# A change to a kernel

A Trainium2 kernel in raw Bass. Each change is traced through the code before it is run; then its result is given, and at the end why.

## The inputs

From the reference program:

~~~python
kernel_name = 'mk_gnn_resnorm_d1_gnn_r32_4e9b6c'
_drawn_inputs = setup_inputs
def setup_inputs(seed: int=0):
    np.random.seed(seed)
    _w = jnp.asarray
    def _rec_inputs():
        import jax
        import jax.numpy as jnp
        _gk = jax.random.key(seed)
        x = -0.000202 + 1 * jax.random.normal(jax.random.fold_in(_gk, 1), (3125, 128), jnp.float32)
        _s = jax.random.randint(jax.random.fold_in(_gk, 2), (25000,), 0, 3125, jnp.int32)
        _d = jax.random.randint(jax.random.fold_in(_gk, 3), (25000,), 0, 3125, jnp.int32)
        _loop = jnp.arange(3125, dtype=jnp.int32)
        src = jnp.concatenate([_s, _d, _loop])
        dst = jnp.concatenate([_d, _s, _loop])
        _o = jnp.argsort(dst, stable=True)
        src = src[_o]
        dst = dst[_o]
        edge_attr_128 = -8.513e-05 + 0.999844 * jax.random.normal(jax.random.fold_in(_gk, 12), (53125, 128), jnp.float32)
        return (x, src, dst, edge_attr_128)
    x, src, dst, edge_attr_128 = _rec_inputs()
    def _L0_gnn_setup():
        import jax, jax.numpy as jnp
        import numpy as np
        N_NODES = 50000
        N_EDGES = 20000
        EMB = 128
        BN_EPS = 1e-05
        key = jax.random.key(seed)
        ks = jax.random.split(key, 8)
        node_feat = jax.random.normal(ks[0], (N_NODES, EMB), dtype=jnp.float32)
        edge_feat = jax.random.normal(ks[1], (N_EDGES, EMB), dtype=jnp.float32)
        src = jax.random.randint(ks[2], (N_EDGES,), 0, N_NODES, dtype=jnp.int64)
        dst = jax.random.randint(ks[3], (N_EDGES,), 0, N_NODES, dtype=jnp.int64)
        eps = jnp.zeros((1,), dtype=jnp.float32)
        W1 = jax.random.normal(ks[4], (EMB, 2 * EMB), dtype=jnp.float32) * (1.0 / np.sqrt(EMB))
        b1 = jnp.zeros((2 * EMB,), dtype=jnp.float32)
        gamma = jnp.ones((2 * EMB,), dtype=jnp.float32)
        beta = jnp.zeros((2 * EMB,), dtype=jnp.float32)
        W2 = jax.random.normal(ks[5], (2 * EMB, EMB), dtype=jnp.float32) * (1.0 / np.sqrt(2 * EMB))
        b2 = jnp.zeros((EMB,), dtype=jnp.float32)
        return {'node_feat': node_feat, 'edge_feat': edge_feat, 'src': src, 'dst': dst, 'eps': eps, 'W1': W1, 'b1': b1, 'gamma': gamma, 'beta': beta, 'W2': W2, 'b2': b2}
    _L0_gnn_all = _L0_gnn_setup()
    _L0_gnn_in = {k: v for k, v in _L0_gnn_all.items() if k in ('eps', 'W1', 'b1', 'gamma', 'beta', 'W2', 'b2')}
    del _L0_gnn_all
    return {'x': x, 'src': src, 'dst': dst, 'edge_attr_128': edge_attr_128, 'L0_gnn_eps': _L0_gnn_in['eps'], 'L0_gnn_W1': _L0_gnn_in['W1'], 'L0_gnn_b1': _L0_gnn_in['b1'], 'L0_gnn_gamma': _L0_gnn_in['gamma'], 'L0_gnn_beta': _L0_gnn_in['beta'], 'L0_gnn_W2': _L0_gnn_in['W2'], 'L0_gnn_b2': _L0_gnn_in['b2']}
def setup_inputs(seed=0):
    import zlib
    import numpy as np
    out = dict(_drawn_inputs(seed))
    spreads = {'L0_gnn_b1': (0.0, 0.1),
     'L0_gnn_gamma': (1.0, 0.2),
     'L0_gnn_beta': (0.0, 0.1),
     'L0_gnn_b2': (0.0, 0.1)}
    factors = {}
    for name, (base, spread) in spreads.items():
        noise = np.random.default_rng([zlib.crc32(name.encode()), seed]).standard_normal(out[name].shape)
        drawn = base * np.exp(spread * noise) if base else spread * noise
        out[name] = jnp.asarray(drawn.astype(out[name].dtype))
    for name, factor in factors.items():
        out[name] = (out[name] * factor).astype(out[name].dtype)
    return out
~~~

## The kernel

This version passes the check below. Parts that the changes do not touch are left out, as marked.

~~~python
from contextlib import ExitStack
import numpy as np
import concourse.bass as bass
from concourse import mybir
ALU = mybir.AluOpType
ACT = mybir.ActivationFunctionType
AX_X = mybir.AxisListType.X
F32 = mybir.dt.float32
F16 = mybir.dt.float16
BF16 = mybir.dt.bfloat16
I32 = mybir.dt.int32
P = 128
BANK = 512
LN_EPS = 1e-5
BN_EPS = 1e-5
ROWS = 2
GROUP = P * ROWS
WIN = 20
# ... lines 19 to 26 stand in the diff
BATCH = 4
BATCHES = 3
CARRY = 8
RING_K = 8
AHEAD = 4
BANKS_C = 3
ACC = 3
SUMS = 5
BANKS_S = 3
LAG = 2
SETTLE = 2
MARGIN = 30
SPARE = 72
# ... lines 40 to 56 stand in the diff
KEEP_FROM = 0
ROUNDS = 16
# ... lines 59 to 72 stand in the diff
    n, d = x.shape
    e = src.shape[0]
    nt, g = -(-n // P), -(-e // GROUP)
    def listed(v):
        return np.pad(v, (0, g * GROUP - e), mode="edge").reshape(g, ROWS, P).transpose(2, 0, 1).reshape(P, g * ROWS)
    rows = np.pad(x, ((0, nt * P - n), (0, 0))).reshape(nt, P, d).transpose(1, 0, 2).reshape(P, nt * d)
    edges = np.pad(edge, ((0, g * GROUP - e), (0, 0))).reshape(g, ROWS, P, d).transpose(2, 0, 1, 3).reshape(P, g * ROWS * d)
    laid = {"x": x, "x_columns": x.T, "x_rows": rows, "src_lists": listed(src), "dst_lists": listed(dst),
            "dst_firsts": dst[::GROUP], "edge_lists": edges}
# ... lines 82 to 84 left out
def gnn_layer(nc, E, x, xt, xp, src, dst, starts, edge, eps, w1, b1, gamma, beta, w2, b2, out):
    N, D = x.shape
# ... lines 87 to 90 left out
    NB = -(-N // BANK)
    G = -(-E // GROUP)
    GL = E - (G - 1) * GROUP
    T = G * ROWS
    GC = GROUPS_C
    NG = G - GC
    F = len(BLOCKS_C)
    ENDS = [sum(BLOCKS_C[:f + 1]) for f in range(F)]
# ... lines 99 to 101 left out
    CNT = 2 * -(-(nominal(GC - 1) + 1 + MARGIN + WIN) // 2)
    SIZES = [hi - lo for lo, hi in zip(STARTS, STARTS[1:] + [CNT])]
# ... lines 104 to 106 left out
    KEYS = NT * WIN
    UNITS = NT * PARTS
    def spans(c_at):
        return [c_at[g - 1] + SETTLE for g in ENDS[:-1]] + [G]
    def share(ready, w):
        for f in range(F - 1):
# ... lines 113 to 116 left out
    def arrange():
        order = [(w + 1) * NG // G > w * NG // G for w in range(G)]
        total = 0
        for _ in range(ROUNDS):
            ready = spans([w for w in range(G) if not order[w]])
            step = (total - GATHER_FIRST) / (NG - 1)
            old, now, m, n, order = order, 0, 0, 0, []
            for w in range(G):
                if total:
                    gathered = n < NG - 1 and (m == GC or now >= GATHER_FIRST + n * step) or w == G - 1
# ... lines 127 to 130 left out
                now += max(own, HITS * (w < HITS_W)) + (u1 - u0) * (SIZES[f] + GAP)
# ... lines 132 to 135 left out
    IN_WINDOW = arrange()
    C_AT = [w for w in range(G) if not IN_WINDOW[w]]
    G_AT = [w for w in range(G) if IN_WINDOW[w]]
    C_OF = {w: m for m, w in enumerate(C_AT)}
    G_OF = {w: n for n, w in enumerate(G_AT)}
    READY = spans(C_AT)
    def units(w):
        return share(READY, w)
    ROW_PIECES = [(t, t + 4) for t in range(0, NT - 5, 4)] + [(NT - 5, NT - 3), (NT - 3, NT - 1), (NT - 1, NT)]
    EARLY = STARTS[-1] // BANK
    KB = -(-GC // CARRY)
    assert D == P and H == HH * P and 0 < GL and GC % 2 == 0 and ENDS[-1] == GC and BANK == 4 * P
    assert KEYS <= BANK and max(SIZES) <= BANK and C_AT[0] == 0 and G_AT[-1] == G - 1 and GC % CHUNK == 0
    assert NG > SLOTS and 4 * (NB - 1) + 1 == NT
    def width(b):
        return min(BANK, N - b * BANK)
    def rows_of(t):
        return NL if t == NT - 1 else P
    out_v = out.rearrange("p (t d) -> p t d", d=D)
    with ExitStack() as ctx:
# ... lines 156 to 160 left out
        at = [0]
        def part(n):
            v = big[:, at[0]:at[0] + n]
            at[0] += n
            assert at[0] <= NT * CNT // 2
# ... lines 166 to 168 left out
        oN = part(NT * D).rearrange("p (t d) -> p t d", d=D)
        hit_all = part(NB * BANK).rearrange("p (b n) -> p b n", b=NB)
        msg = part(ROWS * D).rearrange("p (j d) -> p j d", d=D)
        grow = part(ROWS * D).rearrange("p (j d) -> p j d", d=D)
        iota_n = part(BANK)
        zeros = part(P)
        dcol = part(T)
        rl = part(2 * BANK).rearrange("p (a n) -> p a n", a=2)
        bst = part(HH * NB * 6).rearrange("p (h b s) -> p h b s", h=HH, b=NB)
# ... lines 178 to 186 left out
        LAPS = -(-G // LAP)
        assert E == N * LAP and GROUP % LAP * (LAP - 1) < LAP
        dst_l = corner(0, T).bitcast(I32)
        src_l = corner(1, GC * ROWS).bitcast(I32)
        hi = corner(2, GC * ROWS).bitcast(I32)
        starts_l = corner(3, G).bitcast(I32)
        same = corner(4, GC)
        gap = corner(5, G - 1)
        past = corner(6, GC)
        least_first, most_first = (corner(i, LAPS * LAP)[0:1, :].bitcast(I32) for i in (7, 8))
        strays = corner(9, G)[0:1, :]
        minus = corner(10, P // 2).bitcast(BF16)
        CORNER = next(m for m in range(GC) if nominal(m) + MARGIN + WIN > CNT - SPARE - 2 * (T + 1))
        xN = sb("xN", [P, NT, D])
        xr = sb("xr", [P, NT, D])
        x3_room = sb("x3_room", [P, NT * D // 2])
        x3 = x3_room[:, :].bitcast(BF16).rearrange("p (t d) -> p t d", d=D)
        aggT = sb("aggT", [P, N + WIN])
        w1_sb = sb("w1_sb", [P, H])
        w2_sb = sb("w2_sb", [P, HH, D])
# ... lines 207 to 214 left out
        b2_l = sb("b2_l", [P, D])
# ... lines 216 to 218 left out
        firsts = sb("firsts", [1, G], I32)
# ... lines 220 to 226 left out
        key = sb("key", [P, GC * ROWS, 2], F16)
        lo = sb("lo", [P, GC * ROWS, 2], F16)
        carry = sb("carry", [P, GC], F16)
        srci = sb("srci", [P, NG * ROWS], I32)
        idx = sb("idx", [P, ROWS], I32)
        ebuf = sb("ebuf", [P, CHUNKS, CHUNK, ROWS * D])
        egat = sb("egat", [P, SLOTS, ROWS * D])
        hit_c = sb("hit_c", [P, BATCHES, BATCH * ROWS, WIN_B])
        hit_g = sb("hit_g", [P, BATCHES_G, BATCH * ROWS, WIN_B])
        hit_k = sb("hit_k", [P, RING_K, KEYS_A + KEYS_E], F16)
        hit_l = sb("hit_l", [P, RING_K, ROWS, P], F16)
        hit_n = sb("hit_n", [P, 2, CARRY, NT], F16)
        tick = sb("tick", [P, 2])
# ... lines 240 to 245 stand in the diff
        x_loaded = [sem(f"x_loaded{b}") for b in range(NB)]
        weights_loaded = sem("weights_loaded")
        sources_loaded = sem("sources_loaded")
        eps_loaded = sem("eps_loaded")
        b2_loaded = sem("b2_loaded")
        columns_loaded = [sem(f"columns_loaded{b}") for b in range(NB)]
        iotas_made = sem("iotas_made")
        constants_made = sem("constants_made")
        eps_made = sem("eps_made")
# ... lines 255 to 287 left out
        window_summed = sem("window_summed")
        window_added = sem("window_added")
# ... lines 290 to 293 left out
        block_added = sem("block_added")
# ... lines 295 to 335 left out
        edge_g = edge.rearrange("p (g c) -> p g c", c=ROWS * D)
        def pieces(b):
            return 4 * b, min(4 * b + 4, NT)
        def columns_of(g):
            return max(0, nominal(g) - MARGIN) // BANK, min(N - 1, nominal(g) + MARGIN + WIN) // BANK
        early_g = columns_of(GC)[0]
        T_ORDER = [0] + [b for i in range(NB) for b in (early_g + i, 1 + i) if (b < NB if b >= early_g else b == 1 + i)]
        T_ORDER = list(dict.fromkeys(T_ORDER))
        X_AT = list(ROWS_W)
        T_AT = list(COLUMNS_W)
        SCALE_AT = list(SCALES_W)
        SLOT_AT = list(SLOTS_W)
        CHUNK_AT = [max(CHUNK * (c - CHUNKS) + CHUNK - 1, min(CHUNK * (c - 2), c + 1)) for c in range(2, GC // CHUNK)]
        W_WEIGHTS = 40
        assert len(SLOT_AT) == SLOTS - 2 and len(set(CHUNK_AT)) == len(CHUNK_AT)
        SUM_B = list(SUMMED)
        SPLIT_B = [b for b in range(NB) if b not in SUM_B]
        SPLIT_AT = list(SPLITS_W)
        REST_AT = list(RESTS_W)
        LAST_AT = [w + 2 for w in REST_AT]
        def store_of(w):
            return next(m for m in range(GC) if C_AT[m] >= w)
        assert len(SPLIT_AT) == len(SPLIT_B) and len(REST_AT) == len(SUM_B) and len(T_AT) == len(SCALE_AT) == len(X_AT) - 1 == NB - 1
        STAGES = list(STAGES_G) + [GC]
        def stage_of(g):
            return next(k for k, end in enumerate(STAGES) if g < end)
        assert all(width(b) == BANK for b in SUM_B) and LAST_AT[-1] < READY[1]
        def load_from(g):
# ... lines 364 to 382 stand in the diff
            sp.dma_start(dst_l[:, 0:FIRST * ROWS], dst[:, 0:FIRST * ROWS]).then_inc(first_lists_loaded, 16)
            sp.dma_start(starts_l[:, 0:FIRST], starts_p[:, 0:FIRST]).then_inc(first_lists_loaded, 16)
            def rows_piece(b):
                t0, t1 = pieces(b)
                sp.dma_start(xN[:, t0:t1, :], xp[:, t0 * D:t1 * D].rearrange("p (t d) -> p t d", d=D)).then_inc(x_loaded[b], 16)
            def columns_piece(b):
                v = slice(b * BANK, b * BANK + width(b))
                sp.dma_start(aggT[:, v], xt[:, v]).then_inc(columns_loaded[b], 16)
            def chunk(c):
                sp.dma_start(ebuf[:, c % CHUNKS, :, :],
                             edge_g[:, c * CHUNK:(c + 1) * CHUNK, :]).then_inc(chunk_loaded[c % CHUNKS], 16)
            def slot(n):
                sp.dma_start(egat[:, n % SLOTS, :], edge_g[:, GC + n, :]).then_inc(slot_loaded[n % SLOTS], 16)
            chunk(0)
# ... lines 397 to 405 stand in the diff
                    sp.wait_ge(window_summed, w + 1)
                    rows_piece(X_AT.index(w))
                if w in T_AT:
                    sp.wait_ge(window_summed, w + 1)
                    columns_piece(T_ORDER[1 + T_AT.index(w)])
                if w in SLOT_AT:
                    sp.wait_ge(window_summed, w + 1)
                    slot(2 + SLOT_AT.index(w))
                if w in G_OF:
                    if G_OF[w] + SLOTS < NG:
                        sp.wait_ge(window_summed, w + 1)
                        slot(G_OF[w] + SLOTS)
                elif C_OF[w] in CHUNK_AT:
                    sp.wait_ge(window_summed, w + 1)
                    chunk(2 + CHUNK_AT.index(C_OF[w]))
                if w == W_WEIGHTS:
# ... lines 422 to 426 left out
                    sp.dma_start(b2_l[:, :], b2.unsqueeze(0).to_broadcast([P, D])).then_inc(b2_loaded, 16)
            sp.wait_ge(path_known, 1)
            flag = sp.value_load(wide[0:1, 0:1], min_val=0, max_val=1)
            with sp.If(flag != 0):
                def group(g):
                    sp.dma_start(ebuf[:, 0, 0, :], edge_g[:, g, :]).then_inc(gen_edges_loaded, 16)
                sp.wait_ge(window_summed, G)
                sp.wait_ge(block_multiplied, F)
                sp.dma_start(dst_again, dst).then_inc(gen_lists_loaded, 16)
                sp.dma_start(src_again, src).then_inc(gen_lists_loaded, 16)
                sp.wait_ge(hidden_stored, NB * HH)
                for b in range(NB):
                    v = slice(b * BANK, b * BANK + width(b))
                    sp.dma_start(aggT[:, v], xt[:, v]).then_inc(gen_x_loaded, 16)
                group(0)
                with sp.Fori(1, G) as g:
# ... lines 443 to 454 left out
        def _(pool):
# ... lines 456 to 471 left out
            def gather(to, ix, op=ALU.bypass):
                pool.sem_inc(gather_released, 1)
                return nc.gpsimd.indirect_dma_start(to, None, x[:, :], bass.IndirectOffsetOnAxis(ap=ix, axis=0),
                                                    compute_op=op)
            pool.wait_ge(sources_loaded, 16)
            for n in range(NG):
                k = n % SLOTS
                pool.wait_ge(slot_loaded[k], 16 * (n // SLOTS) + 16)
                for j in range(ROWS):
                    m = n * ROWS + j
                    gather(egat[:, k, j * D:(j + 1) * D], srci[:, m:m + 1], ALU.add).then_inc(slot_gathered[k], 16)
            pool.wait_ge(x_rest_made, len(SPLIT_B))
            pool.wait_ge(x_rest_stored, len(SUM_B))
            pool.wait_ge(block_multiplied, F)
            pool.wait_ge(b2_loaded, 16)
            nc.gpsimd.tensor_tensor(xN[:, :, :], xN[:, :, :], b2_l[:, :].unsqueeze(1).to_broadcast([P, NT, D]),
                                    ALU.add).then_inc(x_b2_added, 1)
            pool.wait_ge(path_known, 1)
            flag = pool.value_load(wide[0:1, 0:1], min_val=0, max_val=1)
            with pool.If(flag != 0):
                nc.gpsimd.iota(iota_n, [[1, BANK]], base=0, channel_multiplier=0,
                               allow_small_or_imprecise_dtypes=True).then_inc(gen_iota_made, 1)
                pool.wait_ge(gen_lists_loaded, 32)
                with pool.Fori(0, G) as g:
                    pool.wait_ge(gen_messages_made, g * 2)
                    nc.gpsimd.tensor_copy(idx[:, 0:ROWS],
                                          src_again[:, bass.ds(g * ROWS, ROWS)]).then_inc(gen_indices_staged, 1)
                    pool.wait_ge(gen_indices_staged, g + 1)
                    for j in range(ROWS):
                        gather(grow[:, j, :], idx[:, j:j + 1]).then_inc(gen_rows_gathered, 16)
                    pool.wait_ge(gen_rows_gathered, g * 32 + 32)
        @block.scalar
        def _(act):
            act.dma_start(src_l[:, 0:FIRST * ROWS], src[:, 0:FIRST * ROWS]).then_inc(first_lists_loaded, 16)
# ... lines 506 to 514 stand in the diff
                v = aggT[:, b * BANK:b * BANK + width(b)]
                nc.scalar.activation(v, v, ACT.Copy, scale=eps_1[:, 1:2]).then_inc(scaled, 1)
            def store(made, stored):
                for n in range(NB * HH):
                    b, h = n // HH, n % HH
                    act.wait_ge(made, n + 1)
                    nc.scalar.activation(hT[:, h, b * BANK:b * BANK + width(b)], ps[:, n % BANKS_C, 0:width(b)],
                                         ACT.Identity, bias=col[:, 0, h:h + 1]).then_inc(stored, 1)
            act.wait_ge(eps_made, 1)
            act.wait_ge(columns_loaded[T_ORDER[0]], 16)
            scale_x(T_ORDER[0], x_scaled)
            for m in range(GC):
                if m == load_from(m):
                    act.wait_ge(lows_made, 2 if m < 2 * LOADS else 6)
# ... lines 529 to 531 left out
                    lows = [nc.snap(r, donate=True, min_val=0, max_val=CNT - WIN) for r in regs]
                for i in range(len(SUM_B)):
                    t0, t1 = pieces(SUM_B[i])
                    if store_of(REST_AT[i]) == m:
                        act.wait_ge(x_rest_summed, i + 1)
                        nc.scalar.activation(xr[:, t0:t1, :], ps[:, ACC + 1, :].rearrange("p (t d) -> p t d", d=D),
                                             ACT.Copy).then_inc(x_rest_stored, 1)
                    if store_of(LAST_AT[i]) == m:
                        act.wait_ge(x_last_summed, i + 1)
                        nc.scalar.activation(x3[:, t0:t1, :], ps[:, ACC + 1, :].rearrange("p (t d) -> p t d", d=D),
                                             ACT.Copy).then_inc(x_last_stored, 1)
                for i in range(1, NB):
                    if store_of(SCALE_AT[i - 1]) == m:
# ... lines 545 to 547 left out
                if m == CORNER:
# ... lines 549 to 552 left out
                nc.scalar.activation(cnt[:, :, bass.ds(lows[m - load_from(m)], WIN)],
                                     ps[:, m % BANKS_C, 0:KEYS].rearrange("p (t n) -> p t n", n=WIN),
# ... lines 555 to 560 left out
            with act.Else():
                store(hidden_made, hidden_stored)
                act.wait_ge(gen_x_loaded, 16 * NB)
                for b in range(NB):
# ... lines 565 to 569 left out
            for b in range(NB):
                hb = hT[:, 0, b * BANK:b * BANK + width(b)]
                nc.scalar.activation(hb, hb, ACT.Relu, scale=scl[:, 0:1], bias=sft[:, 0:1]).then_inc(relu_half0_made, 1)
                if b >= ACT_FROM:
                    hb = hT[:, 1, b * BANK:b * BANK + width(b)]
# ... lines 575 to 581 left out
            def normalise(a):
# ... lines 583 to 585 left out
                for t in range(t0, t1):
                    k = (t - t0) * D
                    nc.scalar.activation(oN[0:r, t, :], ps[0:r, (a + 4) % 8, k:k + D], ACT.Identity,
# ... lines 589 to 596 left out
        def _(pe):
            def fill(bank, n, v=iota_b[:, :]):
                for _ in range(n):
                    nc.tensor.matmul(ps[:, bank, 0:KEYS_B], v[:, 0:P], v[:, 0:KEYS_B], start=True, stop=True,
                                     skip_group_check=True)
            pe.wait_ge(head_filler_made, 1)
            fill(0, FILL_HEAD, hit_k[:, RING_K - 1, :])
            pe.wait_ge(iotas_made, 3)
            def sum_rest(i):
                b = SUM_B[i]
# ... lines 607 to 612 left out
                nc.tensor.matmul(ps[:, ACC + 1, :], ident[:, :], xN[:, t0:t1, :].rearrange("p t d -> p (t d)"),
                                 start=True, stop=False, skip_group_check=True)
                nc.tensor.matmul(ps[:, ACC + 1, :].rearrange("p (t d) -> p t d", d=D), minus, upper(xN[:, t0:t1, :]),
                                 start=False, stop=False, skip_group_check=True).then_inc(x_rest_summed, 1)
            def sum_last(i):
                t0, t1 = pieces(SUM_B[i])
                pe.wait_ge(x_rest_stored, i + 1)
                nc.tensor.matmul(ps[:, ACC + 1, :].rearrange("p (t d) -> p t d", d=D), minus, upper(xr[:, t0:t1, :]),
                                 start=False, stop=True, skip_group_check=True).then_inc(x_last_summed, 1)
            def hidden(n0, n1, complete, made, stored):
                for n in range(n0, n1):
# ... lines 624 to 627 left out
                    nc.tensor.matmul(ps[:, n % BANKS_C, 0:width(b)], w1_sb[:, h * P:(h + 1) * P],
                                     aggT[:, b * BANK:b * BANK + width(b)], start=True,
                                     stop=True).then_inc(made, 1)
            def multiply(f, u0, u1):
                for u in range(u0, u1):
                    t, n = u // PARTS, u % PARTS
                    if f == 0 and u % (4 * PARTS) == 0:
                        if t // 4 in SPLIT_B:
                            pe.wait_ge(x_rest_made, SPLIT_B.index(t // 4) + 1)
                            pe.wait_ge(x_last_made, SPLIT_B.index(t // 4) + 1)
                        else:
                            pe.wait_ge(x_last_stored, SUM_B.index(t // 4) + 1)
                    if u == 0 and f == TEST_F + 1:
                        pe.wait_ge(path_known, 1)
                    if u == 0:
                        pe.wait_ge(counts_stored, ENDS[f])
                        if f >= 2:
                            pe.wait_ge(block_added, f - 1)
                    part_v = x3[:, t, :] if n == 2 else upper((xN, xr)[n][:, t:t + 1, :])[:, 0, :]
                    last = nc.tensor.matmul(ps[:, ACC + f % 2, 0:SIZES[f]], part_v,
                                            cnt[:, t, STARTS[f]:STARTS[f] + SIZES[f]], start=(u == 0),
                                            stop=(u == UNITS - 1), skip_group_check=True)
                    if u == UNITS - 1:
# ... lines 651 to 657 stand in the diff
            def counted(m):
                return ps[:, m % BANKS_C, 0:KEYS].rearrange("p (t n) -> p t n", n=WIN)
            def counts_a(m):
                if m >= BANKS_C:
                    pe.wait_ge(counts_stored, m - BANKS_C + 1)
                fill(m % BANKS_C, next((n for hi, n in FILLS if m < hi), 0))
                pe.wait_ge(key_hits_made, m + 1)
                if m > 0:
                    if (m - 1) % CARRY == 0:
                        pe.wait_ge(carry_hits_made, (m - 1) // CARRY + 1)
                    nc.tensor.matmul(counted(m)[:, :, 0], hit_l[:, (m - 1) % RING_K, 1, :],
                                     hit_n[:, (m - 1) // CARRY % 2, (m - 1) % CARRY, :], start=True, stop=False,
                                     skip_group_check=True)
                nc.tensor.matmul(counted(m)[:, :, 0:WIN_A], hit_l[:, m % RING_K, 0, :],
                                 hit_k[:, m % RING_K, 0:KEYS_A].rearrange("p (t n) -> p t n", n=WIN_A),
                                 start=(m == 0), stop=False, skip_group_check=True)
            def counts_b(m):
                nc.tensor.matmul(counted(m)[:, :, FROM_B:WIN], hit_l[:, m % RING_K, 1, :],
                                 hit_k[:, m % RING_K, KEYS_A:KEYS_A + KEYS_B].rearrange("p (t n) -> p t n", n=WIN_B),
                                 start=False, stop=True, skip_group_check=True).then_inc(counts_made, 1)
            for w in range(G):
# ... lines 679 to 686 stand in the diff
                    if n % BATCH == 0:
                        pe.wait_ge(slot_hits_made, n // BATCH + 1)
                    pe.wait_ge(slot_gathered[k], 32 * (n // SLOTS) + 32)
                    rows_v = egat[:, k, :]
                    hits = hit_g[:, n // BATCH % BATCHES_G, :, :]
                    h = n % BATCH * ROWS
                else:
                    m = C_OF[w]
                    a = m // CHUNK % CHUNKS
                    if m % BATCH == 0:
                        pe.wait_ge(chunk_hits_made, m // BATCH + 1)
                    if m % CHUNK == 0:
                        pe.wait_ge(chunk_loaded[a], 16 * (m // CHUNK // CHUNKS) + 16)
                    rows_v = ebuf[:, a, m % CHUNK, :]
                    hits = hit_c[:, m // BATCH % BATCHES, :, :]
                    h = m % BATCH * ROWS
                edge_sum(w, 0, rows_v, hits[:, h, :])
                if w in REST_AT:
                    sum_rest(REST_AT.index(w))
                if w in LAST_AT:
                    sum_last(LAST_AT.index(w))
                if w in C_OF:
                    counts_a(C_OF[w])
                else:
                    multiply(f, ua, u1)
                edge_sum(w, 1, rows_v, hits[:, h + 1, :])
                if w in C_OF:
                    counts_b(C_OF[w])
                    multiply(f, ua, u1)
                if w == W_WORST:
                    pe.wait_ge(worst_found, 2)
                    pe.wait_ge(block_added, TEST_F)
                    nc.tensor.matmul(ps[:, ACC + (TEST_F + 1) % 2, 0:1], ones[:, :], over[:, TESTS + 1:TESTS + 2],
                                     start=True, stop=True).then_inc(worst_shared, 1)
            multiply(F - 1, 0, UNITS)
            pe.wait_ge(counts_stored, GC)
            pe.wait_ge(weights_loaded, 80)
            hidden(0, NB * HH, sums_complete, hidden_made, hidden_stored)
            def preload(a0, a1):
                for a in range(a0, a1):
                    t0, t1 = ROW_PIECES[a]
                    r = rows_of(t1 - 1)
                    nc.tensor.matmul(ps[0:r, (a + 4) % 8, 0:(t1 - t0) * D], ident[0:r, 0:r],
                                     xN[0:r, t0:t1, :].rearrange("p t d -> p (t d)"), start=True, stop=False,
                                     skip_group_check=True)
            def products():
                for a, (t0, t1) in enumerate(ROW_PIECES):
# ... lines 734 to 736 left out
                    for t in range(t0, t1):
                        r = rows_of(t)
                        k = (t - t0) * P
                        for h in range(HH):
                            last = nc.tensor.matmul(ps[0:r, (a + 4) % 8, k:k + D], hT[:, h, t * P:t * P + r], w2_sb[:, h, :],
                                                    start=False, stop=(h == HH - 1), skip_group_check=True)
                    last.then_inc(rows_made, 1)
# ... lines 744 to 747 left out
            with pe.If(flag == 0):
                pe.wait_ge(hidden_stored, NB * HH)
                preload(4, len(ROW_PIECES))
                products()
            with pe.Else():
                pe.wait_ge(hidden_stored, NB * HH)
# ... lines 754 to 756 left out
                for b in range(NB):
                    last = nc.tensor.matmul(ps[:, b, :], zeros, iota_n, start=True, stop=False,
                                            skip_group_check=True)
                last.then_inc(gen_products_made, 1)
                with pe.Fori(0, G) as g:
                    for j in range(ROWS):
                        pe.wait_ge(gen_hits_made, g * ROWS + j + 1)
                        for b in range(NB):
                            last = nc.tensor.matmul(ps[:, b, :], msg[:, j, :], hit_all[:, b, :], start=False,
                                                    stop=False, skip_group_check=True)
                        last.then_inc(gen_products_made, 1)
                for b in range(NB):
                    last = nc.tensor.matmul(ps[:, b, :], zeros, iota_n, start=False, stop=True,
                                            skip_group_check=True)
                last.then_inc(gen_products_made, 1)
                pe.wait_ge(gen_sums_complete, NB)
                hidden(0, NB * HH, gen_sums_complete, gen_hidden_made, gen_hidden_stored)
                pe.wait_ge(gen_hidden_stored, NB * HH)
# ... lines 775 to 777 left out
        def _(dve):
            nc.vector.memset(hit_k[:, RING_K - 1, :], 1.0).then_inc(head_filler_made, 1)
            nc.vector.memset(epsc[:, 0:1], BN_EPS).then_inc(bounds_made, 1)
            nc.vector.memset(epsc[:, 1:2], LN_EPS).then_inc(bounds_made, 1)
            nc.vector.memset(aggT[:, N:N + WIN], 0.0).then_inc(bounds_made, 1)
            nc.vector.memset(over[:, :], -1.0).then_inc(bounds_made, 1)
            for k, v in enumerate((WIN_A - 1, WIN - 1, WIN, -1, 0, 0, FROM_B)):
                nc.vector.memset(limit[:, k:k + 1], float(v)).then_inc(bounds_made, 1)
            dst_g = dst_l.rearrange("p (g t) -> p g t", t=ROWS)
            src_g = src_l.rearrange("p (g t) -> p g t", t=ROWS)
# ... lines 788 to 801 left out
            def stage_keys(k):
# ... lines 803 to 806 left out
                for t, span in ((0, WIN_A), (1, WIN_B)):
                    nc.vector.scalar_tensor_tensor(out=key_g[:, g0:g1, t, :], in0=hi_g[:, g0:g1, t].unsqueeze(2).to_broadcast([P, n, 2]),
                                                   scalar=float(span), in1=rel_g[:, g0:g1, t].unsqueeze(2).to_broadcast([P, n, 2]),
                                                   op0=ALU.mult, op1=ALU.add).then_inc(key_made, 1)
                nc.vector.scalar_tensor_tensor(out=lo[:, ROWS * g0:ROWS * g1, :],
                                               in0=hi[:, ROWS * g0:ROWS * g1].unsqueeze(2).to_broadcast([P, ROWS * n, 2]),
                                               scalar=float(-P),
                                               in1=src_l[:, ROWS * g0:ROWS * g1].unsqueeze(2).to_broadcast([P, ROWS * n, 2]),
                                               op0=ALU.mult, op1=ALU.add).then_inc(lo_made, 1)
            def stage_carry(k):
# ... lines 817 to 821 left out
                nc.vector.scalar_tensor_tensor(out=carry[:, g0:g1], in0=hi_g[:, g0:g1, 1], scalar=1.0, in1=same[:, g0:g1],
                                               op0=ALU.add, op1=ALU.mult).then_inc(carry_made, 1)
# ... lines 824 to 839 left out
            def find_gaps():
                nc.vector.tensor_tensor(gap, starts_l[:, 1:G], starts_l[:, 0:G - 1], ALU.subtract).then_inc(tests_made, 1)
                dve.wait_ge(tests_made, 5)
                find(2, gap, ALU.max)
            def find_past(t, done):
                dve.wait_ge(tests_made, done)
                nc.vector.tensor_tensor(past, rel_s[:, t, 0:GC], gap[:, 0:GC], ALU.subtract).then_inc(tests_made, 1)
# ... lines 847 to 863 left out
            def hits(r, n, to):
                near = r.rearrange("p (g t) -> p g t", t=ROWS).unsqueeze(3).to_broadcast([P, n, ROWS, WIN_B])
                return nc.vector.tensor_tensor(to[:, 0:n * ROWS, :].rearrange("p (g t) c -> p g t c", t=ROWS),
                                               iota_w[:, :, :].unsqueeze(1).to_broadcast([P, n, ROWS, WIN_B]), near, ALU.is_equal)
            def hits_c(b):
                if b >= BATCHES:
                    dve.wait_ge(window_summed, C_AT[BATCH * (b - BATCHES + 1) - 1] + 1)
                n = min(BATCH, GC - b * BATCH)
                dve.wait_ge(rel_made, stage_of(b * BATCH + n - 1) + 1)
                hits(rel[:, ROWS * b * BATCH:ROWS * (b * BATCH + n)], n, hit_c[:, b % BATCHES, :, :]).then_inc(chunk_hits_made, 1)
            def hits_g(b):
                if b >= BATCHES_G:
                    dve.wait_ge(window_summed, G_AT[BATCH * (b - BATCHES_G + 1) - 1] + 1)
                g = GC + b * BATCH
                n = min(BATCH, G - 1 - g)
                if n:
                    last = hits(rel[:, ROWS * g:ROWS * (g + n)], n, hit_g[:, b % BATCHES_G, :, :])
                if g + BATCH >= G:
                    dve.wait_ge(last_made, 2)
                    last = hits(rel_last[:, :], 1, hit_g[:, b % BATCHES_G, n * ROWS:, :])
                last.then_inc(slot_hits_made, 1)
            def hits_k(m):
                r = m % RING_K
                if m >= RING_K:
                    dve.wait_ge(counts_made, m - RING_K + 3)
                if m in [0] + STAGES[:-1]:
                    dve.wait_ge(key_made, 2 * stage_of(m) + 2)
                    dve.wait_ge(lo_made, stage_of(m) + 1)
                def pairs(v):
                    return v.rearrange("p (n two) -> p n two", two=2)
                keys = key[:, 2 * m:2 * m + 4, :].rearrange("p (g j) two -> p g j two", j=ROWS)
                nc.vector.tensor_tensor(hit_k[:, r:r + 2, 0:KEYS_A].rearrange("p g (n two) -> p g n two", two=2),
                                        pairs(iota_k[:, 0:KEYS_A]).unsqueeze(1).to_broadcast([P, 2, KEYS_A // 2, 2]),
                                        keys[:, :, 0, :].unsqueeze(2).to_broadcast([P, 2, KEYS_A // 2, 2]),
                                        ALU.is_equal).then_inc(first_keys_made, 1)
# ... lines 899 to 908 left out
            def hits_n(b):
                if b >= 2:
                    dve.wait_ge(counts_made, CARRY * (b - 1) + 1)
                n = min(CARRY, GC - b * CARRY)
# ... lines 913 to 922 left out
            def part_3(b):
                t0, t1 = pieces(b)
                v = xr[:, t0:t1, :]
                dve.wait_ge(x_rest_made, SPLIT_B.index(b) + 1)
                nc.vector.tensor_tensor(x3[:, t0:t1, :], v, upper(v), ALU.subtract).then_inc(x_last_made, 1)
            def add_block(f, done):
                dve.wait_ge(block_multiplied, f + 1)
                dve.wait_ge(window_added, done)
                v = aggT[:, STARTS[f]:STARTS[f] + SIZES[f]]
                nc.vector.tensor_tensor(v, v, ps[:, ACC + f % 2, 0:SIZES[f]], ALU.add).then_inc(block_added, 1)
            dve.wait_ge(first_lists_loaded, 48)
            stage_places(0)
            dve.wait_ge(iotas_made, 4)
            hits_c(0)
            stage_keys(0)
            hits_k(0)
            stage_carry(0)
            hits_n(0)
            hits_k(2)
            dve.wait_ge(firsts_loaded, 16)
            dve.wait_ge(bands_made, 2)
            clamp(0, 2 * LOADS, 0)
            for w in range(G + LAG):
                if w >= LAG:
                    v = w - LAG
                    if v in C_OF:
                        g = C_OF[v]
                        n = g - load_from(g)
                        if n == 0:
                            dve.wait_ge(lows_made, 2 if g < 2 * LOADS else 6)
                            regs_c = [dve.alloc_register(f"first_c{g}_{i}") for i in range(load_to(g) - g)]
                            dve.load(regs_c, firsts[0:1, g:g + len(regs_c)])
                            lows_c = [nc.snap(r, donate=True, min_val=0, max_val=N - 1) for r in regs_c]
                        first = lows_c[n]
                    else:
                        g = GC + G_OF[v]
                        n = g % LOADS
                        if n == 0 or G_OF[v] == 0:
                            dve.wait_ge(lows_made, 4 if g - n < CLAMP_G else 6)
                            regs_g = [dve.alloc_register(f"first_g{g}_{i}") for i in range(LOADS)]
                            dve.load(regs_g, firsts[0:1, g - n:g - n + LOADS])
                            lows_g = [nc.snap(r, donate=True, min_val=0, max_val=N - 1) for r in regs_g]
                        first = lows_g[n]
                    b0, b1 = columns_of(g)
                    if v < 4 * NB or b0 != b1:
                        dve.wait_ge(x_scaled, max(T_ORDER.index(b) for b in range(b0, b1 + 1)) + 1)
                    dve.wait_ge(window_summed, v + 1)
# ... lines 970 to 976 stand in the diff
                        hits_k(m + AHEAD)
                    if m % BATCH == 1 and m + BATCH - 1 < GC:
                        hits_c(m // BATCH + 1)
                    if m % CARRY == 2 and m // CARRY + 1 < KB:
                        hits_n(m // CARRY + 1)
                elif w in G_OF and G_OF[w] % BATCH == 1 and G_OF[w] + BATCH - 1 < NG:
                    hits_g(G_OF[w] // BATCH + 1)
                for k in range(1, len(STAGES)):
                    if w == STAGES_W[k - 1]:
# ... lines 986 to 988 left out
                if w == W_IDENT:
# ... lines 990 to 993 left out
                if w == W_LISTS:
                    dve.wait_ge(lists_loaded, 48)
                    nearness(GC, G, rel_gathered_made)
                if w == W_LISTS + 1:
                    dve.wait_ge(rel_gathered_made, 1)
                    hits_g(0)
                if w == W_CLAMP:
                    clamp(GC - GC % LOADS, CLAMP_G, 2)
                if w == W_CLAMPS:
                    clamp(2 * LOADS, G, 4)
                if w in SPLIT_AT:
                    rest(SPLIT_B[SPLIT_AT.index(w)])
                if w - 1 in SPLIT_AT:
                    part_3(SPLIT_B[SPLIT_AT.index(w - 1)])
                if w == W_LAST:
# ... lines 1009 to 1012 left out
                    nc.vector.tensor_tensor(rel_last[:, :], rel[:, T - ROWS:T], pads[:, :], ALU.add).then_inc(last_made, 1)
                if w == W_TESTS:
                    find_first_rows()
                if w == W_TESTS + TEST_STEP:
                    find_second_rows()
                if w == W_TESTS + 2 * TEST_STEP:
                    find_gaps()
                if w == W_TESTS + 3 * TEST_STEP:
                    find_past(0, 6)
                if w == W_TESTS + 4 * TEST_STEP:
                    find_past(1, 8)
                if w == W_TESTS + 5 * TEST_STEP:
                    find_strays()
                if w == W_TESTS + 6 * TEST_STEP:
                    find_worst()
                if w == W_TESTS + 8 * TEST_STEP:
                    nc.vector.memset(cnt[:, :, CNT - SPARE:CNT], 0.0).then_inc(spare_zeroed, 1)
                if w == W_SHARED:
                    dve.wait_ge(worst_shared, 1)
                    nc.vector.tensor_scalar(wide[:, :], ps[:, ACC + (TEST_F + 1) % 2, 0:1], 0.5, None,
# ... lines 1033 to 1042 stand in the diff
                    b, h = n // HH, n % HH
                    dve.wait_ge(stored, n + 1)
                    nc.vector.bn_stats(bst[:, h, b, :],
                                       hT[:, h, b * BANK:b * BANK + width(b)]).then_inc(hidden_stats_made, 1)
            def last_sums():
                add_block(F - 1, G)
                dve.wait_ge(block_added, F)
                nc.vector.memset(tick[:, 0:1], 0.0).then_inc(sums_complete, NB - EARLY)
            dve.wait_ge(path_known, 1)
# ... lines 1052 to 1055 left out
            with dve.Else():
# ... lines 1057 to 1061 left out
                nc.vector.tensor_tensor(dcol[:, T - ROWS:T], dcol[:, T - ROWS:T], pads[:, :],
                                        ALU.add).then_inc(gen_columns_made, 1)
                dve.wait_ge(gen_columns_made, 2)
                dve.wait_ge(gen_iota_made, 1)
                dve.wait_ge(gen_x_scaled, NB)
                with dve.Fori(0, G) as g:
                    dve.wait_ge(gen_edges_loaded, g * 16 + 16)
                    dve.wait_ge(gen_rows_gathered, g * 32 + 32)
                    for j in range(ROWS):
                        dve.wait_ge(gen_products_made, g * ROWS + (j + 1))
                        nc.vector.tensor_tensor(msg[:, j, :], ebuf[:, 0, 0, j * D:(j + 1) * D], grow[:, j, :],
                                                ALU.add).then_inc(gen_messages_made, 1)
                        for b in range(NB):
                            last = nc.vector.tensor_scalar(hit_all[:, b, :], iota_n, float(b * BANK),
                                                           dcol[:, bass.ds(g * ROWS + j, 1)], ALU.add, ALU.is_equal)
                        dve.wait_ge(gen_messages_made, g * ROWS + (j + 1))
                        last.then_inc(gen_hits_made, 1)
                dve.wait_ge(gen_products_made, G * ROWS + 2)
                for b in range(NB):
                    v = aggT[:, b * BANK:b * BANK + width(b)]
                    nc.vector.tensor_tensor(v, v, ps[:, b, 0:width(b)], ALU.add).then_inc(gen_sums_complete, 1)
                hidden_stats(gen_hidden_stored)
            dve.wait_ge(hidden_stats_made, NB * HH)
# ... lines 1085 to 1096 left out
            for b in range(ACT_FROM):
                r = rl[:, b % 2, 0:width(b)]
                hb = hT[:, 1, b * BANK:b * BANK + width(b)]
                if b >= 2:
                    dve.wait_ge(relu_half1_made, b - 1)
                nc.vector.tensor_scalar(r, hb, scl[:, 1:2], sft[:, 1:2], ALU.mult, ALU.add).then_inc(half1_scaled, 1)
                dve.wait_ge(half1_scaled, b + 1)
                nc.vector.tensor_scalar(hb, r, 0.0, None, ALU.max).then_inc(relu_half1_made, 1)
            def stats(a):
# ... lines 1106 to 1108 left out
                for t in range(t0, t1):
                    k = (t - t0) * D
                    nc.vector.bn_stats(lst[0:r, t, :], ps[0:r, (a + 4) % 8, k:k + D]).then_inc(row_stats_made, 1)
# ... lines 1112 to 1133 left out
            for t in range(t0, t1):
                k = (t - t0) * D
                nc.vector.tensor_scalar(oN[:, t, :], ps[:, 2, k:k + D], lrs[:, t:t + 1], lnb[:, t:t + 1],
                                        ALU.mult, ALU.add).then_inc(late_rows_normalised, 1)
            shifts(7)
def kernel(**inputs):
# ... lines 1140 to 1151 left out
    gnn_layer(nc, inputs["src"].shape[0], *args, out)
# ... lines 1153 to 1155 left out
~~~

## The check

Each version is built for the chip and then run in the instruction-level simulator with its race detector on. The run must end, and the outputs must be finite and agree with the reference within bounds. A version can fail by a data race, a semaphore race, a deadlock, NaN or inf, wrong values, a read of memory that it has not written, or a refusal by the build. The simulator fills memory that was never written with NaN and refuses most reads of bytes that still belong to an earlier tile. The race detector takes semaphore waits and drains, with what follows from them, as order. Queue order serves between TensorE's matmuls and transposes, except in the row-tile case below; on another engine it does not order a compute instruction's write after an earlier compute instruction's read, whatever the distance. It also counts as data races, when nothing orders them, two engines on one PSUM bank and 32-partition quadrant, reads included; two matmuls from different row tiles of one tiling mode into one bank and quadrant; and two Pool instructions in which different Q7 cores both read or both write the same 16 partitions, the cores being counted from each operand's start partition. A wait on an engine's compute instruction covers its earlier compute instructions. Most reads of SBUF or PSUM bytes last written under another tensor's name are refused, padding included.

## Change 1, to the kernel above

~~~diff
--- before.py
+++ after.py
@@ -19,8 +19,8 @@
 WIN_A = 12
 FROM_B = 5
 WIN_B = 15
-GROUPS_C = 158
-BLOCKS_C = (12, 12, 17, 25, 30, 30, 22, 10)
+GROUPS_C = 160
+BLOCKS_C = (12, 12, 17, 25, 30, 30, 24, 10)
 CHUNK = 2
 CHUNKS = 4
 SLOTS = 7
@@ -40,17 +40,19 @@
 LOADS = 16
 PAD = 8192
 PARTS = 3
+RING_S = 6
 SLOTS_W = (2, 6, 10, 14, 18)
-SUMMED = (0, 1, 2, 3, 4, 5)
-SPLITS_W = (26,)
-RESTS_W = (7, 10, 13, 16, 19, 23)
-ROWS_W = (1, 4, 7, 10, 13, 16, 19)
-COLUMNS_W = (1, 22, 25, 28, 31, 34)
-SCALES_W = (5, 30, 33, 36, 39, 43)
+SUMMED = (0, 1, 2, 3)
+SPLITS_W = (18, 21, 25)
+RESTS_W = (5, 8, 11, 14)
+ROWS_W = (0, 3, 6, 9, 12, 15, 18)
+COLUMNS_W = (3, 22, 26, 50, 56, 62)
+SCALES_W = (7, 31, 35, 58, 64, 70)
 STAGES_G = (16, 48, 96)
-STAGES_W = (5, 14, 20)
-W_LISTS = 2
-W_IDENT = 5
+STAGES_W = (5, 17, 23)
+W_LISTS = 3
+W_IDENT = 3
+W_TESTS = 92
 PORT = 14
 BATCHES_G = 2
 KEEP = 0
@@ -59,14 +61,14 @@
 SUM = 670
 COUNT = 750
 KEPT = 0
-HITS = 2280
+HITS = 2350
 HITS_W = 16
 GAP = 6
 GATHER_FIRST = 15000
 ACT_FROM = 5
 TEST_STEP = 3
-FILL_HEAD = 11
-FILLS = ((20, 1),)
+FILL_HEAD = 16
+FILLS = ((5, 1),)
 LOAD_0 = 4
 def lay_out(inputs):
     x, src, dst, edge = (np.asarray(inputs[name]) for name in ("x", "src", "dst", "edge_attr_128"))
@@ -240,6 +242,9 @@
         epsc = sb("epsc", [P, 2])
         warm = sb("warm", [1, 1])
         ps = ctx.enter_context(nc.psum_tensor("ps", [P, 8, BANK], F32))
+        def sum_of(w):
+            at = 2 * P * (w % RING_S // BANKS_S)
+            return ps[:, SUMS + w % BANKS_S, at:at + WIN]
         first_lists_loaded = sem("first_lists_loaded")
         lists_loaded = sem("lists_loaded")
         firsts_loaded = sem("firsts_loaded")
@@ -364,19 +369,21 @@
             return 0 if g < LOAD_0 else max(LOAD_0, g - g % LOADS)
         def load_to(g):
             return LOAD_0 if g < LOAD_0 else min(g - g % LOADS + LOADS, GC)
-        CLAMP_G = min(GC - GC % LOADS + 3 * LOADS, G)
+        CLAMP_G = min(GC - GC % LOADS + 3 * LOADS, G - LOADS)
         W_CLAMP = 2
         W_CLAMPS = READY[0] + 12
         assert G_AT[0] > 1 and W_CLAMP < G_AT[0] + LAG and W_CLAMPS < min(C_AT[2 * LOADS], G_AT[CLAMP_G - GC])
-        W_TESTS = READY[0] + 8
+        def light(w):
+            return w in G_OF or C_OF[w] % BATCH == BATCH - 1
+        ADD_AT = [next(w for w in range(READY[f] + 1, G) if light(w)) for f in range(1, F - 1)] + [G + 1]
         W_LAST = W_TESTS - 2
         FIRST = STAGES[0] + 1
         assert W_LISTS + 1 < G_AT[0] and W_LISTS < STAGES_W[0]
-        TEST_F = next(f for f in range(1, F) if READY[f] + 5 > W_TESTS + 8 * TEST_STEP)
-        W_WORST = READY[TEST_F] + 5
+        TEST_F = next(f for f in range(1, F) if READY[f] + 8 > W_TESTS + 8 * TEST_STEP)
+        W_WORST = READY[TEST_F] + 8
         W_SHARED = W_WORST + 4
         assert W_TESTS + 8 * TEST_STEP < W_WORST and W_SHARED + 2 < READY[TEST_F + 1]
-        assert sum(w in C_OF for w in range(W_SHARED)) < CORNER
+        assert W_TESTS + 8 * TEST_STEP + LAG < C_AT[CORNER]
         @block.sync
         def _(sp):
             starts_p = starts.unsqueeze(0).to_broadcast([P, G])
@@ -397,9 +404,9 @@
             slot(0)
             sp.dma_start(firsts[:, :], starts.unsqueeze(0)).then_inc(firsts_loaded, 16)
             columns_piece(T_ORDER[0])
+            chunk(1)
             sp.dma_start(dst_l[:, FIRST * ROWS:T], dst[:, FIRST * ROWS:T]).then_inc(lists_loaded, 16)
             sp.dma_start(starts_l[:, FIRST:G], starts_p[:, FIRST:G]).then_inc(lists_loaded, 16)
-            chunk(1)
             slot(1)
             for w in range(G):
                 if w in X_AT:
@@ -506,9 +513,9 @@
             act.dma_start(srci[:, :], src[:, GC * ROWS:T]).then_inc(sources_loaded, 16)
             act.dma_start(eps_1[:, 0:1], eps.unsqueeze(0).to_broadcast([P, 1]),
                           allow_slow_non_contiguous=True).then_inc(eps_loaded, 16)
-            act.dma_start(src_l[:, FIRST * ROWS:], src[:, FIRST * ROWS:GC * ROWS]).then_inc(lists_loaded, 16)
             act.wait_ge(bounds_made, 2)
             nc.scalar.activation(warm[0:1, 0:1], epsc[0:1, 0:1], ACT.Sqrt).then_inc(table_warmed, 1)
+            act.dma_start(src_l[:, FIRST * ROWS:], src[:, FIRST * ROWS:GC * ROWS]).then_inc(lists_loaded, 16)
             act.wait_ge(eps_loaded, 16)
             nc.scalar.activation(eps_1[:, 1:2], eps_1[:, 0:1], ACT.Copy, bias=1.0).then_inc(eps_made, 1)
             def scale_x(b, scaled):
@@ -651,7 +658,7 @@
                         last.then_inc(block_multiplied, 1)
             def edge_sum(w, j, rows_v, hits_v):
                 c0, n = (0, WIN_A) if j == 0 else (FROM_B, WIN_B)
-                last = nc.tensor.matmul(ps[:, SUMS + w % BANKS_S, c0:c0 + n], rows_v[:, j * D:(j + 1) * D], hits_v[:, 0:n],
+                last = nc.tensor.matmul(sum_of(w)[:, c0:c0 + n], rows_v[:, j * D:(j + 1) * D], hits_v[:, 0:n],
                                         start=(j == 0), stop=(j == ROWS - 1), skip_group_check=True)
                 if j == ROWS - 1:
                     last.then_inc(window_summed, 1)
@@ -679,8 +686,8 @@
                 f, u0, u1 = units(w)
                 ua = u0 + (u1 - u0 + 1) // 2
                 multiply(f, u0, ua)
-                if w >= BANKS_S:
-                    pe.wait_ge(window_added, w - BANKS_S + 1)
+                if w >= RING_S:
+                    pe.wait_ge(window_added, w - RING_S + 1)
                 if w in G_OF:
                     n = G_OF[w]
                     k = n % SLOTS
@@ -970,7 +977,7 @@
                     if v > 0:
                         dve.wait_ge(window_added, v)
                     to = aggT[:, bass.ds(first, WIN)]
-                    nc.vector.tensor_tensor(to, to, ps[:, SUMS + v % BANKS_S, 0:WIN], ALU.add).then_inc(window_added, 1)
+                    nc.vector.tensor_tensor(to, to, sum_of(v), ALU.add).then_inc(window_added, 1)
                 if w in C_OF:
                     m = C_OF[w]
                     if m % 2 == 0 and m + AHEAD < GC:
@@ -1033,10 +1040,10 @@
                                             ALU.is_gt).then_inc(wide_made, 1)
                     dve.wait_ge(wide_made, 1)
                     nc.vector.memset(tick[:, 0:1], 0.0).then_inc(path_known, 1)
-                if w - 1 in READY[1:F]:
-                    add_block(READY.index(w - 1) - 1, w - LAG + 1)
-                    dve.wait_ge(block_added, READY.index(w - 1))
-                    if READY.index(w - 1) == F - 1:
+                if w in ADD_AT:
+                    add_block(ADD_AT.index(w), w - LAG + 1)
+                    if w == ADD_AT[F - 2]:
+                        dve.wait_ge(block_added, F - 1)
                         nc.vector.memset(tick[:, 1:2], 0.0).then_inc(sums_complete, EARLY)
             def hidden_stats(stored):
                 for n in range(NB * HH):
~~~

### Trace

1. The diff, in order.
- `GROUPS_C` 158 to 160 and `BLOCKS_C` 22 to 24: lengths of count groups, gathered groups and lists.
- `RING_S = 6` is new, with `BANKS_S` kept at 3. The schedule tuples (`SUMMED`, `SPLITS_W`, `RESTS_W`, `ROWS_W`, `COLUMNS_W`, `SCALES_W`, `STAGES_W`) and `W_LISTS`, `W_IDENT`, `W_TESTS` move.
- `HITS`, `FILL_HEAD`, `FILLS`: cost model and filler matmuls.
- `sum_of(w)`: a PSUM view in banks 5 to 7, at column 0 or 256.
- `CLAMP_G`, `light`, `ADD_AT`, `TEST_F`, `W_WORST`, and one assertion.
- `chunk(1)` moves before the list loads; the `src_l` load moves after the warming activation.
- `edge_sum` and the window add use `sum_of`; the PE wait becomes `window_added >= w - RING_S + 1`.
- `add_block` runs at `ADD_AT`; the `block_added` wait is kept only at the last entry.

2. Constants and assertions. E = 53125 gives G = 208 and GL = 133. GC = 160, NG = 48, and the blocks sum to 160. NB = 7, so SPLIT_B is 4, 5, 6 with three `SPLITS_W`, and there are four `RESTS_W` for four `SUMMED`. T_AT and SCALE_AT have six entries, X_AT seven. SLOT_AT has five = SLOTS - 2. `GC % CHUNK` is 0. LAST_AT ends at 16. The printed length assertions hold. Most of those depending on READY need the left-out lines of `arrange`, so they cannot be evaluated here.

3. Chunks. CHUNK_AT begins 0, 2, 4, 6, 7, 8, 9, 11. Does chunk 4 overwrite chunk 0 too early? It is issued after `window_summed >= w + 1` at C index 4, and chunk 0 serves indices 0 and 1. Chunk 5 comes at index 6 and reuses indices 2 and 3; chunk 6 at 7 reuses 4 and 5. All are read before the wait passes. Moving `chunk(1)` earlier changes only issue order, since `chunk_loaded[1]` is its own semaphore.

4. PSUM ring addresses. `at = 2 * P * (w % RING_S // BANKS_S)`, bank `SUMS + w % BANKS_S`.
- w = 0, 1, 2: banks 5, 6, 7, columns 0 to 19.
- w = 3, 4, 5: banks 5, 6, 7, columns 256 to 275.
- w = 6: bank 5, column 0 again.
The column ranges are disjoint and inside 512, so bytes of two windows do not overlap until w + 6.

5. Does `start=True` of window 3 damage window 0's sum? It clears the bits of bank 5, not its data. Window 0's two matmuls precede it in TensorE order and neither adds again, so the value in columns 0 to 19 survives. The numbers are unharmed.

6. Is reuse of the same columns ordered? At w = 6 PE waits `window_added >= 1`, which is window 0's add. At w = 100 it waits for 95, window 94's add, the previous user of those columns. At w = 207 it waits for 202. Byte reuse is closed by that wait.

7. Is the bank itself protected? The add of window 0 is `nc.vector.tensor_tensor(to, to, sum_of(v), ALU.add)`, a VectorE read of bank 5 across all partitions. Window 3's `edge_sum` writes bank 5 across all partitions. The old wait at w = 3 was `window_added >= 1`; it placed that add before the write. The new guard `if w >= RING_S` issues no wait at all at w = 3. The Trainium skill's PSUM page says a PE write against a VectorE access in one bank and quadrant collides even at disjoint columns, so the column offset does not help.

8. Is there another chain from add 0 to window 3's first matmul? Add 0 is issued at DVE loop w = 2, after `window_summed >= 1`. Since `W_LISTS + 1 < G_AT[0]`, windows 0 to 4 are count windows, so C_OF[3] = 3. PE's waits up to `edge_sum(3, 0, ...)` are these:
- `chunk_hits_made >= 1` at m = 0, made by `hits_c(0)` before the DVE loop.
- `chunk_loaded` at m = 0 and 2, raised by SP; chunk 1 is issued before any window wait.
- `key_hits_made` up to 3 in `counts_a(2)`, served by `hits_k(0)` and `hits_k(2)`, both before the loop.
- `carry_hits_made >= 1`, from `hits_n(0)`, before the loop.
- `counts_stored` is not waited for until m = 3, after this matmul.
- `multiply` with units has no units this early, as READY[0] is at least 13; `sum_rest` starts at w = 5.
None follows add 0. The first keys made after it come from `hits_k(6)` in iteration 2, which PE needs at m = 6. In the other direction, add 0 waits for window 0 only. So the read and the write are unordered.

9. A middle window. For windows 100 and 103, both in bank 6, PE at 103 waits `window_added >= 98`, which covers window 97. Key batches run four groups ahead of their use, so among count windows they do not order add 100 before 103 either. Some windows may be ordered through a batch or `block_added`, but the first case in step 8 needs no such detail.

10. `ADD_AT`. It has six entries for f = 1 to 6 plus G + 1 = 209, and the DVE loop runs to 209. Does `add_block` wait for something it cannot get? At iteration w the latest window add is v = w - 2, so `window_added` reaches w - 1, equal to the argument `w - LAG + 1`. At 209 it asks 208, after window 207. That closes.

11. Dropped `block_added` waits. A window add after an `add_block` writes aggT with no wait on the block add. Overlap depends on STARTS and the clamped firsts, whose lines are partly left out. Block f's columns should lie behind later windows, but the printed lines do not settle it. It is at most a second race. The `sums_complete` increment of `EARLY` still sits behind `block_added >= F - 1`, covering all seven adds.

12. Other places. CLAMP_G is min(208, 192) = 192, so groups 160 to 191 use `lows_made` 4 and later ones 6, matching `clamp(2 * LOADS, G, 4)`. T_ORDER is 0, 4, 1, 5, 2, 6, 3; column 1 is scaled near window 31, about when group 31 first touches it, and ACT's way there depends on PE windows whose `window_added` wait needs only adds six or more back. No deadlock is seen. W_WORST is READY + 8, after the matching add, at most a few windows past READY + 1.

13. Weighing. Every operand stays legal, sums keep their values, and no cycle is seen. The fault is that six windows share three banks while the wait now tracks column reuse only. The first pair is PE writing window 3 into bank 5 against VectorE reading window 0 there, with nothing ordering them on any schedule. The forecast is a data race of the PSUM bank kind, met in the first windows.

Verdict before the run: it fails with a data race (chance of passing: 5 in 100).

### Result

The version failed with a data race.

~~~text
PsumBankConflict: PSUM bank conflict (core 0): DVE READ(ps) and the earlier PE WRITE(ps) both use PSUM bank 5, partitions 0-31, and nothing orders them: the earlier instruction is PE instruction #34 and engine DVE is only synchronized with PE instructions through #20.
Prior Instruction I-2451 :  PE Matmult out=[dt.float32@ps_set+2816:[[4096, 128], [1, 12]]] in=[dt.float32@hit_c_set+90:[[360, 128], [1, 12]], dt.float32@ebuf_set+768:[[2048, 128], [1, 128]]] start_tensor_calc=True stop_tensor_calc=False tile_size=(128, 128) tile_position=(0, 0) 
Current Instruction I-5051 : DVE TensorTensor out=[dt.float32@aggT_set:R[DVE_tmp_5054][[3145, 128], [1, 20]]] in=[dt.float32@aggT_set:R[DVE_tmp_5054][[3145, 128], [1, 20]], dt.float32@ps_set+2560:[[4096, 128], [1, 20]]] op=AluOpType.add  update:S[window_added]++1
~~~

## Trying a fix

Steps 7 and 8 found it: in bank 5 the message's DVE read at `ps_set+2560` is window 0's add, and PE #34, writing at `ps_set+2816`, is window 3's first matmul. Adjacent windows can share a bank as a pair, added only when both are summed, so the six-window ring stays.

~~~diff
--- before.py
+++ after.py
@@ -244,6 +244,6 @@
         ps = ctx.enter_context(nc.psum_tensor("ps", [P, 8, BANK], F32))
         def sum_of(w):
-            at = 2 * P * (w % RING_S // BANKS_S)
-            return ps[:, SUMS + w % BANKS_S, at:at + WIN]
+            at = 2 * P * (w % 2)
+            return ps[:, SUMS + w % RING_S // 2, at:at + WIN]
         first_lists_loaded = sem("first_lists_loaded")
         lists_loaded = sem("lists_loaded")
@@ -687,6 +687,6 @@
                 ua = u0 + (u1 - u0 + 1) // 2
                 multiply(f, u0, ua)
-                if w >= RING_S:
-                    pe.wait_ge(window_added, w - RING_S + 1)
+                if w >= RING_S and w % 2 == 0:
+                    pe.wait_ge(window_added, w - RING_S + 2)
                 if w in G_OF:
                     n = G_OF[w]
@@ -974,5 +974,5 @@
                     if v < 4 * NB or b0 != b1:
                         dve.wait_ge(x_scaled, max(T_ORDER.index(b) for b in range(b0, b1 + 1)) + 1)
-                    dve.wait_ge(window_summed, v + 1)
+                    dve.wait_ge(window_summed, min(v - v % 2 + 2, G))
                     if v > 0:
                         dve.wait_ge(window_added, v)
~~~

Each bank now holds windows 2k and 2k+1. VectorE reads it only after both are summed, and PE begins window 2k+6 only after both adds, so read and write are ordered both ways. The new risk is a cycle, since an even add waits one window longer; hit batches run at least three windows ahead, which leaves room. A second fault behind the first, such as the dropped `block_added` waits, remains possible but seems unlikely. Chance of passing: 77 in 100.

The patched version passed the check.

The run confirms the pairing with both changed waits taken together, and no deadlock or second fault came up; no hunk was tested alone, and the patched version was not run on a chip. It cures the fault and keeps six slots, but gives up the overlap of an even window's add with its partner's matmuls. The forecast's "at least three windows ahead" is more than the printed lines show for `hits_g(0)`: the assertion `W_LISTS + 1 < G_AT[0]` guarantees one, and the lines of `arrange` that would settle the distance are partly left out.

## Why change 1 failed

The rule that decides the case stands in the check's text and on the Trainium skill's PSUM page: two engines must not use one bank and quadrant unordered, disjoint columns included. Before the change, `w - BANKS_S + 1` made PE wait for the add of the bank's previous window, so one wait covered both the bytes and the bank.

A chip would be harmed where the two overlap: the page measures an error and wrong reads. This kernel on a chip: not run.

The trace in hindsight. Steps 7 and 8 decided it, and both hold: the missing guard at w = 3, and no other chain from add 0 to window 3's matmul.

Step 11's doubt, window adds after an `add_block` without `block_added`, was not reached by the failing run. The patched version keeps those lines and passed, so no race shows there in the run made. Step 10's no-deadlock reading is borne out in the same way, though with the patched waits.

Steps 2, 11 and 12 rested partly on left-out lines: `arrange`, `clamp`, `nominal`. Step 8's idle `multiply` and its key and carry counts also lean on left-out lines, but the message confirms the pair. Step 8's list of PE's waits leaves out `head_filler_made` and `iotas_made`, which stand before PE's window loop; neither depends on add 0, so its conclusion stands.

To carry over. When a PSUM ring is deepened by packing more windows into the same banks, check the reuse wait per bank and quadrant, not per column: each VectorE read must be ordered, one way or the other, with every TensorE write to any column of its bank in the same quadrant, and so must the accesses of any two engines there.
